# A change to a kernel

A Trainium2 kernel in Tile for eight cores. Each change is traced through the code before it is run; then its result is given, and at the end why.

## The inputs

From the reference program:

~~~python
kernel_name = 'mk_recurrent_d1_jaxref_r4_f74a61'
~~~

The reference program's inputs, by name, type and shape, before any split over the cores:

~~~text
L0_attn_x: bfloat16 [16, 512, 256]
L0_attn_W_down: bfloat16 [256, 128]
L0_attn_b_down: bfloat16 [128]
L0_attn_W_in: bfloat16 [128, 512]
L0_attn_conv_w: bfloat16 [256, 4]
L0_attn_conv_b: bfloat16 [256]
L0_attn_W_x: bfloat16 [256, 64]
L0_attn_W_dt: bfloat16 [32, 256]
L0_attn_b_dt: bfloat16 [256]
L0_attn_A_log: bfloat16 [256, 16]
L0_attn_D_skip: bfloat16 [256]
L0_attn_W_out: bfloat16 [256, 128]
L0_attn_ln_g: bfloat16 [128]
L0_attn_ln_b: bfloat16 [128]
L0_attn_W_up: bfloat16 [128, 256]
L0_attn_b_up: bfloat16 [256]
L0_ffn_gate: bfloat16 [256, 8]
L0_ffn_W1: bfloat16 [8, 256, 512]
L0_ffn_b1: bfloat16 [8, 512]
L0_ffn_W2: bfloat16 [8, 512, 256]
L0_ffn_b2: bfloat16 [8, 256]
~~~

## The kernel

This version passes the check below.

~~~python
from contextlib import ExitStack
from concourse import mybir, bass
from concourse.masks import make_identity
AF = mybir.ActivationFunctionType
Op = mybir.AluOpType
AX = mybir.AxisListType
BF = mybir.dt.bfloat16
F32 = mybir.dt.float32
ET = mybir.EngineType
D = 256
BD = 128
NST = 16
E = 8
H = 512
L = 512
NB = 2
T = NB * L
SEGS = ((0, 0, 512, 4, 512, 0), (1, 0, 384, 4, 384, 0), (1, 384, 128, 16, 130, 2))
UNITS = [(si, ng, d) for si, (_, _, _, gn, _, _) in enumerate(SEGS) for ng in range(NST // gn) for d in range(2)]
NU = len(UNITS)
ESET = "natural_log_exp_and_others"
def input_shard_spec():
    return {"L0_attn_x": (("core_a", "core_b", "hbm"), None, None)}
def kernel(tc, ins, outs):
    nc = tc.nc
    v, s, g, pe, sy = nc.vector, nc.scalar, nc.gpsimd, nc.tensor, nc.sync
    ins = {k: a[tuple(slice(None) for _ in a.shape)] for k, a in ins.items()}
    out = outs[0][:, :, :]
    P = "L0_attn_"
    xbc_d = nc.dram_tensor("xbc_d", (NB, 32, L), BF)
    gt_d = nc.dram_tensor("gt_d", (NB, E, L), BF)
    with ExitStack() as es:
        cp = es.enter_context(tc.sbuf_pool(name="const", bufs=1))
        wk = es.enter_context(tc.sbuf_pool(name="work", bufs=2))
        pp = es.enter_context(tc.psum_pool(name="ps", bufs=1))
        es.enter_context(tc.manual_schedule(engines={ET.PE, ET.Activation, ET.DVE, ET.Pool, ET.SP}))
        def mm(dtype=F32, shape=(128, 512)):
            return pp.tile(list(shape), dtype, name="mm", tag="mm", bufs=4)
        def dep(a, b):
            tc.add_manual_dep(a.ins, b.ins.name, mybir.DependencyInfo(mybir.DependencyClass.Sync, mybir.DependencyReason.DATA), reason="order")
        x_sb = cp.tile([128, 8, D], BF, name="x_sb")
        xsrc = ins[P + "x"].rearrange("b (j p) d -> p (b j) d", p=128)
        w_in = cp.tile([128, 512], BF, name="w_in")
        gate = cp.tile([128, 2, E], BF, name="gate")
        convw = wk.tile([128, 256, 4], BF, name="convw", tag="yz", bufs=1)
        w_down = cp.tile([128, 2, BD], BF, name="w_down")
        vec = cp.tile([128, 11], BF, name="vec")
        w_x = cp.tile([128, 2, 64], BF, name="w_x")
        w_dt = cp.tile([32, 256], BF, name="w_dt")
        alog = cp.tile([128, 2, NST], BF, name="alog")
        w1 = [cp.tile([128, 2, H], BF, name=f"w1_{e}") for e in range(E)]
        w2 = [cp.tile([128, 4, D], BF, name=f"w2_{e}") for e in range(E)]
        b1r = cp.tile([128, E, 128], BF, name="b1r")
        b2r = cp.tile([8, D], BF, name="b2r")
        w_out = cp.tile([128, 2, BD], BF, name="w_out")
        w_up = cp.tile([128, D], BF, name="w_up")
        w1s = ins["L0_ffn_W1"].rearrange("e (k p) h -> p e k h", p=128)
        w2s = ins["L0_ffn_W2"].rearrange("e (k p) d -> p e k d", p=128)
        def ld(o, i):
            sy.dma_start(out=o, in_=i)
        def load_expert(e):
            ld(w1[e][:], w1s[:, e])
            ld(w2[e][:], w2s[:, e])
        es.enter_context(nc.allow_non_contiguous_dma(reason="per-partition vectors"))
        for h in range(4):
            (sy if h % 2 == 0 else s).dma_start(out=x_sb[:, 2 * h:2 * h + 2, :], in_=xsrc[:, 2 * h:2 * h + 2, :])
        s.dma_start(out=w_in[:], in_=ins[P + "W_in"])
        s.dma_start(out=gate[:], in_=ins["L0_ffn_gate"].rearrange("(k p) e -> p k e", p=128))
        ld(w_down[:], ins[P + "W_down"].rearrange("(k p) m -> p k m", p=128))
        ld(vec[:, 0:1], ins[P + "b_down"].unsqueeze(1))
        ld(convw[:].rearrange("p d k -> p (d k)"), ins[P + "conv_w"].flatten().unsqueeze(0).to_broadcast([128, 1024]))
        ld(vec[:, 1:3], ins[P + "conv_b"].rearrange("(k p) -> p k", p=128))
        ld(w_x[:], ins[P + "W_x"].rearrange("(k p) m -> p k m", p=128))
        ld(w_dt[:], ins[P + "W_dt"])
        ld(vec[:, 3:5], ins[P + "b_dt"].rearrange("(k p) -> p k", p=128))
        ld(alog[:], ins[P + "A_log"].rearrange("(k p) n -> p k n", p=128))
        ld(vec[:, 5:7], ins[P + "D_skip"].rearrange("(k p) -> p k", p=128))
        b1v = ins["L0_ffn_b1"].rearrange("e (m h) -> m e h", m=4)
        for r in range(4):
            ld(b1r[32 * r:32 * r + 1], b1v[r:r + 1])
        ld(b2r[:], ins["L0_ffn_b2"])
        load_expert(0)
        load_expert(1)
        ld(vec[:, 7:8], ins[P + "ln_g"].unsqueeze(1))
        ld(vec[:, 8:9], ins[P + "ln_b"].unsqueeze(1))
        ld(vec[:, 9:11], ins[P + "b_up"].rearrange("(k p) -> p k", p=128))
        ld(w_out[:], ins[P + "W_out"].rearrange("(k p) m -> p k m", p=128))
        ld(w_up[:], ins[P + "W_up"])
        ident = cp.tile([128, 128], BF, name="ident")
        make_identity(nc, ident[:])
        ones = cp.tile([128, 512], BF, name="ones")
        eps = cp.tile([128, 1], F32, name="eps")
        mhalf = cp.tile([128, 4], F32, name="mhalf")
        hp = cp.tile([128, NB, 4 + L], BF, name="hp")
        inv128 = cp.tile([128, 128], BF, name="inv128")
        dA = [cp.tile([128, 2080], F32, name=f"dA{i}") for i in range(3)]
        junk = cp.tile([128, 1], F32, name="junk")
        v.memset(eps[:], 1e-5)
        v.memset(ones[:], 1.0)
        v.memset(mhalf[:], -0.5)
        v.memset(hp[:, :, 0:4], 0.0)
        v.memset(inv128[:], 1.0 / BD)
        for t in dA:
            v.memset(t[:, 0:2048].rearrange("p (n t) -> p n t", n=4)[:, :, 0:1], 0.0)
        s.activation(junk[:], eps[:], AF.Sqrt)
        def warm(n):
            w = mm()
            for _ in range(n):
                pe.matmul(w[:], lhsT=ones[:, 0:128], rhs=ones[:], start=True, stop=True)
        st = cp.tile([128, 8, 6], F32, name="st")
        mv = cp.tile([128, 8, 2], F32, name="mv")
        rstd = cp.tile([128, 8], F32, name="rstd")
        sd = cp.tile([128, 8], F32, name="sd")
        xn = wk.tile([128, 8, D], BF, name="xn", tag="hc", bufs=2)
        xnT = cp.tile([128, 2, T], BF, name="xnT")
        xT = wk.tile([128, 2, T], BF, name="xT", tag="hs", bufs=2)
        vecf = cp.tile([128, 11], F32, name="vecf")
        wk4 = cp.tile([128, 4, 256], BF, name="wk4")
        def transposes(src, j2):
            pt = mm(BF, (128, 2, 2, 128))
            for jj in range(2):
                for k in range(2):
                    pe.transpose(pt[:, k, jj, :], src[:, 2 * j2 + jj, 128 * k:128 * k + 128], ident[:])
            return pt
        def evac(eng, dst, j2, pt):
            o, i = dst[:, :, 256 * j2:256 * j2 + 256], pt[:].rearrange("p k j t -> p k (j t)")
            if eng is s:
                s.copy(o, i)
            else:
                v.tensor_copy(out=o, in_=i)
        def stats(*js):
            for j in js:
                v.bn_stats(out=st[:, j, :], in_=x_sb[:, j, :])
        def aggr(b):
            for j in range(4 * b, 4 * b + 4):
                v.bn_aggr(out=mv[:, j, :], in_=st[:, j, :])
        def norm(*js):
            for j in js:
                v.tensor_scalar(out=xn[:, j, :], in0=x_sb[:, j, :], scalar1=mv[:, j, 0:1], scalar2=rstd[:, j:j + 1],
                                op0=Op.subtract, op1=Op.mult)
        xc = cp.tile([128, 2, NB, L], BF, name="xc")
        zs = cp.tile([128, 2, NB, L], BF, name="zs")
        dt = cp.tile([128, 2, NB, L], BF, name="dt")
        dtx = cp.tile([128, 2, NB, L], BF, name="dtx")
        xd = cp.tile([64, NB, L], BF, name="xd")
        def down(b, eng):
            ph = mm()
            for k in range(2):
                pe.matmul(ph[:], lhsT=w_down[:, k, :], rhs=xnT[:, k, L * b:L * b + L], start=(k == 0), stop=(k == 1))
            if eng is s:
                s.activation(hp[:, b, 4:4 + L], ph[:], AF.Identity, bias=vecf[:, 0:1])
            else:
                v.tensor_scalar(out=hp[:, b, 4:4 + L], in0=ph[:], scalar1=vecf[:, 0:1], scalar2=None, op0=Op.add)
        def conv(b, d):
            pc = mm()
            for k in range(4):
                pe.matmul(pc[:], lhsT=wk4[:, k, 128 * d:128 * d + 128], rhs=hp[:, b, 1 + k:1 + k + L], start=(k == 0), stop=(k == 3))
            s.activation(xc[:, d, b, :], pc[:], AF.Silu, bias=vecf[:, 1 + d:2 + d])
        def zproj(b, d):
            pz = mm()
            pe.matmul(pz[:], lhsT=w_in[:, 256 + 128 * d:384 + 128 * d], rhs=hp[:, b, 4:4 + L], start=True, stop=True)
            s.activation(zs[:, d, b, :], pz[:], AF.Silu)
        def xproj(b):
            px = mm(F32, (64, 512))
            for d in range(2):
                pe.matmul(px[:], lhsT=w_x[:, d, :], rhs=xc[:, d, b, :], start=(d == 0), stop=(d == 1))
            v.tensor_copy(out=xd[:, b, :], in_=px[:])
            ld(xbc_d[b], xd[32:64, b, :])
        def dtproj(b):
            for d in range(2):
                pd = mm()
                pe.matmul(pd[:], lhsT=w_dt[:, 128 * d:128 * d + 128], rhs=xd[0:32, b, :], start=True, stop=True)
                s.activation(dt[:, d, b, :], pd[:], AF.Softplus, bias=vecf[:, 3 + d:4 + d])
        def dtxmul(b, d):
            v.tensor_tensor(out=dtx[:, d, b, :], in0=dt[:, d, b, :], in1=xc[:, d, b, :], op=Op.mult)
        cs = cp.tile([128, E], F32, name="cs")
        lgt = cp.tile([128, 8, E], F32, name="lgt")
        t8 = cp.tile([128, 8, E], F32, name="t8")
        u8 = cp.tile([128, 8, E], F32, name="u8")
        mx = cp.tile([128, 8, 8], F32, name="mx")
        sm = cp.tile([128, 8], F32, name="sm")
        gb = cp.tile([128, NB, 4, E], BF, name="gb")
        gbc = [cp.tile([128, E, L], BF, name=f"gbc{b}") for b in range(NB)]
        gT = cp.tile([8, NB, L], BF, name="gT")
        sel8 = cp.tile([8, 2, 128], BF, name="sel8")
        B8 = [128, 8, E]
        def logits(lg_ps, js):
            for j in js:
                for k in range(2):
                    pe.matmul(lg_ps[:, j, :], lhsT=xT[:, k, 128 * j:128 * j + 128], rhs=gate[:, k, :], start=(k == 0), stop=(k == 1))
        def gate1(lg_ps):
            v.tensor_copy(out=cs[:], in_=lg_ps[:, 8, :])
            v.tensor_tensor(out=t8[:], in0=mv[:, :, 0:1].to_broadcast(B8), in1=cs[:].unsqueeze(1).to_broadcast(B8), op=Op.mult)
            v.tensor_tensor(out=lgt[:], in0=lg_ps[:, 0:8, :], in1=t8[:], op=Op.subtract)
            v.tensor_tensor(out=lgt[:], in0=lgt[:], in1=rstd[:].unsqueeze(2).to_broadcast(B8), op=Op.mult)
            for j in range(8):
                v.max(out=mx[:, j, :], in_=lgt[:, j, :])
            v.tensor_tensor(out=t8[:], in0=lgt[:], in1=mx[:, :, 0:1].to_broadcast(B8), op=Op.subtract)
            v.tensor_tensor(out=lgt[:], in0=lgt[:], in1=mx[:, :, 1:2].to_broadcast(B8), op=Op.is_ge)
        def gate_tanh():
            s.activation(t8[:], t8[:], AF.Tanh, scale=0.5)
        def gate2():
            v.tensor_scalar(out=u8[:], in0=t8[:], scalar1=-1.0, scalar2=1.0, op0=Op.mult, op1=Op.add)
            v.reciprocal(out=u8[:], in_=u8[:])
            v.scalar_tensor_tensor(out=t8[:].rearrange("p a b -> p (a b)"), in0=t8[:].rearrange("p a b -> p (a b)"), scalar=1.0,
                                   in1=u8[:].rearrange("p a b -> p (a b)"), op0=Op.add, op1=Op.mult)
            v.reduce_sum(out=sm[:], in_=t8[:], axis=AX.X)
            v.reciprocal(out=sm[:], in_=sm[:])
            v.tensor_tensor(out=t8[:], in0=t8[:], in1=lgt[:], op=Op.mult)
            v.tensor_tensor(out=t8[:], in0=t8[:], in1=sm[:].unsqueeze(2).to_broadcast(B8), op=Op.mult)
            v.reduce_sum(out=sm[:], in_=t8[:], axis=AX.X)
            v.tensor_scalar(out=sm[:], in0=sm[:], scalar1=1e-12, scalar2=None, op0=Op.max)
            v.reciprocal(out=sm[:], in_=sm[:])
            v.tensor_tensor(out=gb[:].rearrange("p b j e -> p (b j) e"), in0=t8[:], in1=sm[:].unsqueeze(2).to_broadcast(B8), op=Op.mult)
        def gate3():
            gt_ps = mm(BF, (8, NB, L))
            for b in range(NB):
                for j in range(4):
                    pe.transpose(gt_ps[:, b, 128 * j:128 * j + 128], gb[:, b, j, :], ident[:])
            v.tensor_copy(out=gT[:], in_=gt_ps[:])
            ld(gt_d[:, :, :].rearrange("b e t -> e b t"), gT[:])
        def gate_pe(e):
            pg = mm()
            pe.matmul(pg[:], lhsT=sel8[:, e, :], rhs=gT[:, 0, :], start=True, stop=True)
            v.tensor_copy(out=gbc[0][:, e, :], in_=pg[:])
        def gate_bc(b, e0, e1):
            ld(gbc[b][:, e0:e1], gt_d[b, e0:e1].unsqueeze(0).to_broadcast([128, e1 - e0, L]))
        Am = cp.tile([128, 2, NST], F32, name="Am")
        diagD = cp.tile([128, 2, 128], BF, name="diagD")
        carry = cp.tile([128, 2, NST], BF, name="carry")
        ypsum = {}
        bcs = {}
        bxs = {}
        hts = {}
        hcs = {}
        def geo(u):
            si, ng, d = UNITS[u]
            b, t0, n, gn, w, pad = SEGS[si]
            return si, ng, d, b, t0, n, gn, w, pad
        def view(t, u):
            _, _, _, _, _, n, gn, w, pad = geo(u)
            return t[:, 0:gn * w].rearrange("p (n t) -> p n t", n=gn)
        def bcload(si, ng, which, i0=0, i1=None):
            b, t0, n, gn, w, pad = SEGS[si]
            i1 = i1 or gn
            key = (si, ng, which)
            if key not in bcs:
                bcs[key] = wk.tile([128, 2048], BF, name="bt" if which == 0 else "ct")
            o = bcs[key][:, 0:gn * n].rearrange("p (n t) -> p n t", n=gn)[:, i0:i1]
            n0 = 16 * which + ng * gn
            ld(o, xbc_d[b, n0 + i0:n0 + i1, t0:t0 + n].unsqueeze(0).to_broadcast([128, i1 - i0, n]))
        def bcview(si, ng, which):
            b, t0, n, gn, w, pad = SEGS[si]
            return bcs[(si, ng, which)][:, 0:gn * n].rearrange("p (n t) -> p n t", n=gn)
        def dazero(u):
            _, _, _, _, _, n, gn, w, pad = geo(u)
            v.memset(view(dA[u % 3], u)[:, :, 0:max(pad, 1)], 0.0)
        def exps(u, i0=0, i1=None):
            si, ng, d, b, t0, n, gn, w, pad = geo(u)
            o = view(dA[u % 3], u)
            c0 = 0 if pad else 1
            for i in range(i0, i1 or gn):
                s.activation(o[:, i, pad + c0:pad + n], dt[:, d, b, t0 + c0:t0 + n], AF.Exp, scale=Am[:, d, ng * gn + i:ng * gn + i + 1])
        def bmul(u, eng, i0=0, i1=None):
            si, ng, d, b, t0, n, gn, w, pad = geo(u)
            i1 = i1 or gn
            if i0 == 0:
                bxs[u] = wk.tile([128, 2080], BF, name="bx", bufs=3)
            eng.tensor_tensor(out=view(bxs[u], u)[:, i0:i1, pad:pad + n],
                              in0=dtx[:, d, b, t0:t0 + n].unsqueeze(1).to_broadcast([128, i1 - i0, n]),
                              in1=bcview(si, ng, 0)[:, i0:i1], op=Op.mult)
        def scan(u, i0=0, i1=None):
            si, ng, d, b, t0, n, gn, w, pad = geo(u)
            i1 = i1 or gn
            if i0 == 0:
                hts[u] = wk.tile([128, 2080], BF, name="ht")
                if pad:
                    v.tensor_copy(out=view(bxs[u], u)[:, :, 0:pad], in_=carry[:, d, :].unsqueeze(2).to_broadcast([128, NST, pad]))
            f = lambda t: t[:, i0 * w:i1 * w]
            v.tensor_tensor_scan(out=f(hts[u]), data0=f(dA[u % 3]), data1=f(bxs[u]), initial=0.0, op0=Op.mult, op1=Op.add)
        def keep(u):
            si, ng, d, b, t0, n, gn, w, pad = geo(u)
            if si == 1:
                v.tensor_copy(out=carry[:, d, ng * gn:ng * gn + gn], in_=view(hts[u], u)[:, :, n - 1])
        def cmul(u, i0=0, i1=None):
            si, ng, d, b, t0, n, gn, w, pad = geo(u)
            i1 = i1 or gn
            if i0 == 0:
                hcs[u] = wk.tile([128, 2048], BF, name="hc", tag="hc", bufs=2)
            o = hcs[u][:, 0:gn * n].rearrange("p (n t) -> p n t", n=gn)
            v.tensor_tensor(out=o[:, i0:i1], in0=view(hts[u], u)[:, i0:i1, pad:pad + n], in1=bcview(si, ng, 1)[:, i0:i1], op=Op.mult)
        def ysum(u, i0=0, i1=None):
            si, ng, d, b, t0, n, gn, w, pad = geo(u)
            i1 = i1 or gn
            if t0 == 0 and ng == 0 and i0 == 0:
                ypsum[(b, d)] = pp.tile([128, L], F32, name=f"y{d}", tag=f"y{d}")
            yp = ypsum[(b, d)][:, t0:t0 + n]
            if ng == 0 and i0 == 0:
                pe.matmul(yp, lhsT=diagD[:, d, :], rhs=xc[:, d, b, t0:t0 + n], start=True, stop=False)
            hv = hcs[u][:, 0:gn * n].rearrange("p (n t) -> p n t", n=gn)
            for i in range(i0, i1):
                pe.matmul(yp, lhsT=ident[:], rhs=hv[:, i, :], start=False, stop=(ng * gn + i == NST - 1))
        oacc = {}
        xgs = {}
        hss = {}
        rel = [None]
        def xgate(f, eng):
            b, e = f // E, f % E
            xgs[f] = wk.tile([128, 2, L], BF, name="xg")
            eng.tensor_tensor(out=xgs[f][:], in0=xnT[:, :, L * b:L * b + L],
                              in1=gbc[b][:, e, :].unsqueeze(1).to_broadcast([128, 2, L]), op=Op.mult)
        def ffn1(f):
            b, e = f // E, f % E
            hs = hss[f] = wk.tile([128, 4, L], BF, name="hs", tag="hs", bufs=2)
            ph = [mm() for _ in range(4)]
            for m in range(4):
                i = pe.matmul(ph[m][:], lhsT=b1r[32 * m:32 * m + 1, e, :], rhs=gbc[b][32 * m:32 * m + 1, e, :], start=True, stop=False)
                if rel[0] is not None:
                    dep(i, rel[0])
            for m in range(4):
                for k in range(2):
                    pe.matmul(ph[m][:], lhsT=w1[e][:, k, 128 * m:128 * m + 128], rhs=xgs[f][:, k, :], start=False, stop=(k == 1))
                rel[0] = s.activation(hs[:, m, :], ph[m][:], AF.Relu)
        def ffn2(f):
            b, e = f // E, f % E
            if e == 0:
                oacc[b] = [pp.tile([128, L], F32, name=f"oacc{dh}", tag=f"oacc{dh}") for dh in range(2)]
                for dh in range(2):
                    pe.matmul(oacc[b][dh][:], lhsT=b2r[:, 128 * dh:128 * dh + 128], rhs=gT[:, b, :], start=True, stop=False)
            for k in range(4):
                for dh in range(2):
                    pe.matmul(oacc[b][dh][:], lhsT=w2[e][:, k, 128 * dh:128 * dh + 128], rhs=hss[f][:, k, :],
                              start=False, stop=(e == E - 1 and k == 3))
        wo_c = cp.tile([128, 2, BD], BF, name="wo_c")
        wom = cp.tile([128, 2], F32, name="wom")
        wup_g = cp.tile([128, D], BF, name="wup_g")
        biasT = cp.tile([128, 2], F32, name="biasT")
        every = cp.tile([128, 8 * 4 * D], BF, name="every")
        def tail_weights():
            g.tensor_scalar(out=wup_g[:], in0=w_up[:], scalar1=vecf[:, 7:8], scalar2=None, op0=Op.mult)
            v.reduce_sum(out=wom[:], in_=w_out[:], axis=AX.X)
            v.tensor_scalar(out=wom[:], in0=wom[:], scalar1=1.0 / BD, scalar2=None, op0=Op.mult)
            for k in range(2):
                v.tensor_scalar(out=wo_c[:, k], in0=w_out[:, k], scalar1=wom[:, k:k + 1], scalar2=None, op0=Op.subtract)
        def tail_bias():
            pb = mm(F32, (128, 2))
            for dh in range(2):
                pe.matmul(pb[:, dh:dh + 1], lhsT=w_up[:, 128 * dh:128 * dh + 128], rhs=vec[:, 8:9], start=True, stop=True)
            v.tensor_tensor(out=biasT[:], in0=pb[:], in1=vecf[:, 9:11], op=Op.add)
        gsT = {}
        tl = {}
        def ffn_end(b):
            gsT[b] = wk.tile([128, 2, L], BF, name="gsT", bufs=1)
            for dh in range(2):
                s.activation(gsT[b][:, dh, :], oacc[b][dh][:], AF.Silu)
            s.preload_act_table_set(ESET)
        def fin_yz(si):
            b, t0, n = SEGS[si][0:3]
            tl[si] = dict(yz=wk.tile([128, 2, L], BF, name="yz", tag="yz", bufs=1))
            for d in range(2):
                v.tensor_tensor(out=tl[si]["yz"][:, d, 0:n], in0=ypsum[(b, d)][:, t0:t0 + n], in1=zs[:, d, b, t0:t0 + n], op=Op.mult)
        def fin_out(si):
            n, t = SEGS[si][2], tl[si]
            pm = mm()
            for d in range(2):
                pe.matmul(pm[:, 0:n], lhsT=wo_c[:, d, :], rhs=t["yz"][:, d, 0:n], start=(d == 0), stop=(d == 1))
            t["mc"] = wk.tile([128, L], BF, name="mc", bufs=1)
            t["sq"] = wk.tile([128, L], BF, name="sq", bufs=1)
            s.activation(t["sq"][:, 0:n], pm[:, 0:n], AF.Square)
            s.copy(t["mc"][:, 0:n], pm[:, 0:n])
        def fin_var(si):
            n, t = SEGS[si][2], tl[si]
            pv = mm()
            pe.matmul(pv[:, 0:n], lhsT=inv128[:], rhs=t["sq"][:, 0:n], start=True, stop=True)
            rs = wk.tile([128, L], F32, name="rs", bufs=1)
            s.activation(rs[:, 0:n], pv[:, 0:n], AF.Ln, bias=eps[:])
            s.activation(rs[:, 0:n], rs[:, 0:n], AF.Exp, scale=-0.5)
            t["mcn"] = wk.tile([128, L], BF, name="mcn", bufs=1)
            v.tensor_tensor(out=t["mcn"][:, 0:n], in0=t["mc"][:, 0:n], in1=rs[:, 0:n], op=Op.mult)
        def fin_up(si):
            (b, t0, n), t = SEGS[si][0:3], tl[si]
            t["pr"] = wk.tile([128, 2, L], BF, name="pr", bufs=1)
            for dh in range(2):
                pu = mm()
                pe.matmul(pu[:, 0:n], lhsT=wup_g[:, 128 * dh:128 * dh + 128], rhs=t["mcn"][:, 0:n], start=True, stop=True)
                v.scalar_tensor_tensor(out=t["pr"][:, dh, 0:n], in0=pu[:, 0:n], scalar=biasT[:, dh:dh + 1],
                                       in1=gsT[b][:, dh, t0:t0 + n], op0=Op.add, op1=Op.mult)
        def fin_tok(si):
            (b, t0, n), t = SEGS[si][0:3], tl[si]
            t["ob"] = wk.tile([128, 4, D], BF, name="ob", bufs=1)
            nj = n // 128
            for j0 in range(0, nj, 2):
                jn = min(2, nj - j0)
                po = mm(F32, (128, 2, D))
                for j in range(j0, j0 + jn):
                    for dh in range(2):
                        c = slice(128 * dh, 128 * dh + 128)
                        pe.matmul(po[:, j - j0, c], lhsT=ident[:], rhs=x_sb[:, 4 * b + t0 // 128 + j, c], start=True, stop=False)
                        pe.matmul(po[:, j - j0, c], lhsT=t["pr"][:, dh, 128 * j:128 * j + 128], rhs=ident[:],
                                  start=False, stop=True)
                s.copy(t["ob"][:, j0:j0 + jn, :], po[:, 0:jn, :])
        def ev_view(si):
            b, t0, n = SEGS[si][0:3]
            f = n // 128 * D
            o = 8 * (t0 // 128 * D)
            return every[:, o:o + 8 * f].rearrange("p (r f) -> p r f", r=8), f
        def exchange(cc, recv, si):
            ev, f = ev_view(si)
            cc.remote_dma_broadcast_einops(ev, tl[si]["ob"][:].rearrange("p j d -> p (j d)")[:, 0:f], remote_sem=recv, repeat="R p f -> S p R f")
            cc.wait_inc(recv, 16, acquire=[ev])
        def store(si):
            b, t0, n = SEGS[si][0:3]
            ev, f = ev_view(si)
            dst = out.rearrange("(r b) t d -> b r t d", b=NB)[b][:, t0:t0 + n, :].rearrange("r (j p) d -> p r j d", p=128)
            if n == 128:
                ld(dst[:, :, 0, :], ev)
            else:
                for r in range(8):
                    ld(dst[:, r], ev[:, r, :].rearrange("p (j d) -> p j d", d=D))
        warm(4)
        stats(0, 1)
        pts = [transposes(x_sb, 0)]
        stats(2, 3)
        pts.append(transposes(x_sb, 1))
        evac(s, xT, 0, pts[0])
        aggr(0)
        s.activation(sd[:, 0:4], mv[:, 0:4, 1], AF.Sqrt, bias=eps[:])
        evac(s, xT, 1, pts[1])
        stats(4)
        g.tensor_tensor(out=wk4[:], in0=w_in[:, 0:256].unsqueeze(1).to_broadcast([128, 4, 256]),
                        in1=convw[:].rearrange("p d k -> p k d"), op=Op.mult)
        g.tensor_copy(out=vecf[:, 0:5], in_=vec[:, 0:5])
        pts.append(transposes(x_sb, 2))
        v.reciprocal(out=rstd[:, 0:4], in_=sd[:, 0:4])
        norm(0, 1, 2, 3)
        warm(4)
        pts.append(transposes(xn, 0))
        evac(s, xnT, 0, pts[3])
        pts.append(transposes(xn, 1))
        evac(v, xnT, 1, pts[4])
        warm(1)
        down(0, s)
        stats(5, 6, 7)
        aggr(1)
        s.activation(sd[:, 4:8], mv[:, 4:8, 1], AF.Sqrt, bias=eps[:])
        s.preload_act_table_set("silu_and_others")
        v.reciprocal(out=rstd[:, 4:8], in_=sd[:, 4:8])
        for j in range(4, 8):
            g.tensor_scalar(out=xn[:, j, :], in0=x_sb[:, j, :], scalar1=mv[:, j, 0:1], scalar2=rstd[:, j:j + 1],
                            op0=Op.subtract, op1=Op.mult)
        lg_ps = pp.tile([128, 9, E], F32, name="lg", tag="y0")
        logits(lg_ps, range(0, 4))
        pts.append(transposes(x_sb, 3))
        evac(v, xT, 2, pts[2])
        evac(v, xT, 3, pts[5])
        conv(0, 0)
        conv(0, 1)
        logits(lg_ps, range(4, 8))
        for k in range(2):
            pe.matmul(lg_ps[:, 8, :], lhsT=ones[:, 0:128], rhs=gate[:, k, :], start=(k == 0), stop=(k == 1))
        gate1(lg_ps)
        xproj(0)
        for w in range(2):
            for i0 in (0, 2):
                bcload(0, 0, w, i0, i0 + 2)
        gate_tanh()
        s.preload_act_table_set("softplus")
        dtproj(0)
        s.preload_act_table_set(ESET)
        warm(4)
        gate2()
        dtxmul(0, 0)
        dtxmul(0, 1)
        g.tensor_copy(out=sel8[:], in_=ident[0:8, 0:2].unsqueeze(2).to_broadcast([8, 2, 128]))
        s.activation(Am[:], alog[:], AF.Exp)
        g.tensor_scalar(out=Am[:], in0=Am[:], scalar1=-1.0, scalar2=None, op0=Op.mult)
        gate3()
        exps(0)
        gate_pe(0)
        bmul(0, v, 0, 2)
        gate_pe(1)
        xgate(0, v)
        gate_bc(0, 2, 4)
        bmul(0, v, 2, 4)
        g.tensor_copy(out=vecf[:, 5:11], in_=vec[:, 5:11])
        for k in range(2):
            g.tensor_scalar(out=diagD[:, k], in0=ident[:], scalar1=vecf[:, 5 + k:6 + k], scalar2=None, op0=Op.mult)
        xgate(1, g)
        warm(3)
        scan(0, 0, 2)
        scan(0, 2, 4)
        bmul(1, v)
        bcload(0, 1, 0)
        load_expert(2)
        bcload(0, 1, 1)
        gate_bc(0, 4, 8)
        load_expert(3)
        PAIRS = [(0, k) for k in range(4)] + [(1, k) for k in range(4)] + [(2, 0)]
        dve_us = {0: 5.6, 1: 4.3, 2: 5.7}
        def mamba(u):
            if u % 2 == 0 and u // 2 + 2 < len(PAIRS):
                bcload(*PAIRS[u // 2 + 2], 0)
            if u == 0:
                exps(1)
            if u + 2 < NU:
                if u + 2 >= 8 and (u + 2 < 11 or u + 2 >= 16):
                    dazero(u + 2)
                exps(u + 2)
                bmul(u + 2, v if u + 2 == 4 else g)
            if u > 0:
                scan(u)
                cmul(u - 1)
                keep(u)
            if u % 2 == 0 and 0 < u // 2 and u // 2 + 1 < len(PAIRS):
                bcload(*PAIRS[u // 2 + 1], 1)
        def b1_norm():
            p2, p3 = transposes(xn, 2), transposes(xn, 3)
            evac(s, xnT, 2, p2)
            evac(s, xnT, 3, p3)
            down(1, s)
        def b1_conv():
            s.preload_act_table_set("silu_and_others")
            for d in range(2):
                conv(1, d)
            for d in range(2):
                zproj(0, d)
            s.preload_act_table_set(ESET)
        def b1_dt():
            s.preload_act_table_set("softplus")
            dtproj(1)
            s.preload_act_table_set(ESET)
        def b1_dtx():
            dtxmul(1, 0)
            dtxmul(1, 1)
        def b0_silu():
            s.preload_act_table_set("silu_and_others")
            for d in range(2):
                zproj(1, d)
            ffn_end(0)
        pieces = {0: [b1_norm], 1: [b1_conv], 2: [lambda: xproj(1)], 3: [b1_dt], 4: [b1_dtx, tail_weights], 5: [tail_bias]}
        def ffn(f, ys):
            ffn1(f)
            if f + 2 < 2 * E:
                xgate(f + 2, g)
            for u in ys:
                ysum(u)
            for p in pieces.get(f, []):
                p()
            if f > 0:
                ffn2(f - 1)
            if f == E:
                b0_silu()
            if f + 4 < E:
                load_expert(f + 4)
            if f == 1:
                gate_bc(1, 0, 4)
            if f == 3:
                gate_bc(1, 4, 8)
        tP, tD = 0.0, 4.5
        u = f = 0
        left = []
        while u < 16 or f < 2 * E:
            if f < 2 * E and (tP <= tD or u >= 16):
                ys = [k for k, t in left if t <= tP + 3.0]
                left = [(k, t) for k, t in left if t > tP + 3.0]
                ffn(f, ys)
                tP += 4.7 + 1.05 * len(ys) + (2.0 if f < 4 else 0)
                if 7 in ys:
                    fin_yz(0)
                    for i, p in enumerate((fin_out, fin_var, fin_up, fin_tok)):
                        pieces.setdefault(max(f + 1 + i, E - 1 + i), []).append(lambda p=p: p(0))
                f += 1
            else:
                mamba(u)
                if u > 0:
                    tD += dve_us[UNITS[u][0]]
                    left.append((u - 1, tD))
                u += 1
        assert max(pieces) < 2 * E, pieces.keys()
        with tc.collective(replica_groups=[list(range(8))], shared_outs=[every[:]], sems=1) as cc:
            exchange(cc, cc.sems[0], 0)
        store(0)
        ffn2(2 * E - 1)
        ffn_end(1)
        cmul(15)
        for k, _ in left:
            ysum(k)
        ysum(15)
        scan(16)
        fin_yz(1)
        fin_out(1)
        fin_var(1)
        cmul(16)
        ysum(16)
        scan(17, 0, 8)
        fin_up(1)
        fin_tok(1)
        with tc.collective(replica_groups=[list(range(8))], shared_outs=[every[:]], sems=2) as cc:
            exchange(cc, cc.sems[0], 1)
            store(1)
            scan(17, 8, 16)
            cmul(17, 0, 8)
            ysum(17, 0, 8)
            cmul(17, 8, 16)
            ysum(17, 8, 16)
            fin_yz(2)
            fin_out(2)
            fin_var(2)
            fin_up(2)
            fin_tok(2)
            exchange(cc, cc.sems[1], 2)
        store(2)
~~~

## The check

Each version is built for the chip and then run in the instruction-level simulator with its race detector on. The run must end, and the outputs must be finite and agree with the reference within bounds. A version can fail by a data race, a semaphore race, a deadlock, NaN or inf, wrong values, a read of memory that it has not written, or a refusal by the build. The simulator fills memory that was never written with NaN and refuses most reads of bytes that still belong to an earlier tile. Tile gives a tile its slot at its first write; tiles of one tag take their slots in the order in which the code first writes them, while other ready work may be reordered; a deadlock over slots is found when the kernel is built. The race detector takes semaphore waits and drains, with what follows from them, as order. Queue order serves between TensorE's matmuls and transposes, except in the row-tile case below; on another engine it does not order a compute instruction's write after an earlier compute instruction's read, whatever the distance. It also counts as data races, when nothing orders them, two engines on one PSUM bank and 32-partition quadrant, reads included; two matmuls from different row tiles of one tiling mode into one bank and quadrant; and two Pool instructions in which different Q7 cores both read or both write the same 16 partitions, the cores being counted from each operand's start partition. A wait on an engine's compute instruction covers its earlier compute instructions. Most reads of SBUF or PSUM bytes last written under another tensor's name are refused, padding included.

## Change 1, to the kernel above

~~~diff
--- before.py
+++ after.py
@@ -64,45 +64,43 @@
         es.enter_context(nc.allow_non_contiguous_dma(reason="per-partition vectors"))
         for h in range(4):
             (sy if h % 2 == 0 else s).dma_start(out=x_sb[:, 2 * h:2 * h + 2, :], in_=xsrc[:, 2 * h:2 * h + 2, :])
-        s.dma_start(out=w_in[:], in_=ins[P + "W_in"])
-        s.dma_start(out=gate[:], in_=ins["L0_ffn_gate"].rearrange("(k p) e -> p k e", p=128))
+        ld(alog[:], ins[P + "A_log"].rearrange("(k p) n -> p k n", p=128))
         ld(w_down[:], ins[P + "W_down"].rearrange("(k p) m -> p k m", p=128))
+        ld(w_in[:], ins[P + "W_in"])
+        ld(convw[:].rearrange("p d k -> p (d k)"), ins[P + "conv_w"].flatten().unsqueeze(0).to_broadcast([128, 1024]))
+        ld(gate[:], ins["L0_ffn_gate"].rearrange("(k p) e -> p k e", p=128))
         ld(vec[:, 0:1], ins[P + "b_down"].unsqueeze(1))
-        ld(convw[:].rearrange("p d k -> p (d k)"), ins[P + "conv_w"].flatten().unsqueeze(0).to_broadcast([128, 1024]))
         ld(vec[:, 1:3], ins[P + "conv_b"].rearrange("(k p) -> p k", p=128))
         ld(w_x[:], ins[P + "W_x"].rearrange("(k p) m -> p k m", p=128))
         ld(w_dt[:], ins[P + "W_dt"])
         ld(vec[:, 3:5], ins[P + "b_dt"].rearrange("(k p) -> p k", p=128))
-        ld(alog[:], ins[P + "A_log"].rearrange("(k p) n -> p k n", p=128))
-        ld(vec[:, 5:7], ins[P + "D_skip"].rearrange("(k p) -> p k", p=128))
+        load_expert(0)
         b1v = ins["L0_ffn_b1"].rearrange("e (m h) -> m e h", m=4)
         for r in range(4):
             ld(b1r[32 * r:32 * r + 1], b1v[r:r + 1])
         ld(b2r[:], ins["L0_ffn_b2"])
-        load_expert(0)
         load_expert(1)
-        ld(vec[:, 7:8], ins[P + "ln_g"].unsqueeze(1))
-        ld(vec[:, 8:9], ins[P + "ln_b"].unsqueeze(1))
-        ld(vec[:, 9:11], ins[P + "b_up"].rearrange("(k p) -> p k", p=128))
-        ld(w_out[:], ins[P + "W_out"].rearrange("(k p) m -> p k m", p=128))
-        ld(w_up[:], ins[P + "W_up"])
+        def load_late():
+            ld(vec[:, 5:7], ins[P + "D_skip"].rearrange("(k p) -> p k", p=128))
+            ld(vec[:, 7:8], ins[P + "ln_g"].unsqueeze(1))
+            ld(vec[:, 8:9], ins[P + "ln_b"].unsqueeze(1))
+            ld(vec[:, 9:11], ins[P + "b_up"].rearrange("(k p) -> p k", p=128))
+            ld(w_out[:], ins[P + "W_out"].rearrange("(k p) m -> p k m", p=128))
+            ld(w_up[:], ins[P + "W_up"])
         ident = cp.tile([128, 128], BF, name="ident")
         make_identity(nc, ident[:])
         ones = cp.tile([128, 512], BF, name="ones")
         eps = cp.tile([128, 1], F32, name="eps")
-        mhalf = cp.tile([128, 4], F32, name="mhalf")
         hp = cp.tile([128, NB, 4 + L], BF, name="hp")
         inv128 = cp.tile([128, 128], BF, name="inv128")
         dA = [cp.tile([128, 2080], F32, name=f"dA{i}") for i in range(3)]
-        junk = cp.tile([128, 1], F32, name="junk")
         v.memset(eps[:], 1e-5)
         v.memset(ones[:], 1.0)
-        v.memset(mhalf[:], -0.5)
         v.memset(hp[:, :, 0:4], 0.0)
         v.memset(inv128[:], 1.0 / BD)
         for t in dA:
             v.memset(t[:, 0:2048].rearrange("p (n t) -> p n t", n=4)[:, :, 0:1], 0.0)
-        s.activation(junk[:], eps[:], AF.Sqrt)
+        s.preload_act_table_set(ESET)
         def warm(n):
             w = mm()
             for _ in range(n):
@@ -179,10 +177,12 @@
         u8 = cp.tile([128, 8, E], F32, name="u8")
         mx = cp.tile([128, 8, 8], F32, name="mx")
         sm = cp.tile([128, 8], F32, name="sm")
+        s2 = cp.tile([128, 8], F32, name="s2")
         gb = cp.tile([128, NB, 4, E], BF, name="gb")
         gbc = [cp.tile([128, E, L], BF, name=f"gbc{b}") for b in range(NB)]
         gT = cp.tile([8, NB, L], BF, name="gT")
         sel8 = cp.tile([8, 2, 128], BF, name="sel8")
+        sel = cp.tile([64, 4, 128], BF, name="sel")
         B8 = [128, 8, E]
         def logits(lg_ps, js):
             for j in js:
@@ -205,11 +205,9 @@
             v.scalar_tensor_tensor(out=t8[:].rearrange("p a b -> p (a b)"), in0=t8[:].rearrange("p a b -> p (a b)"), scalar=1.0,
                                    in1=u8[:].rearrange("p a b -> p (a b)"), op0=Op.add, op1=Op.mult)
             v.reduce_sum(out=sm[:], in_=t8[:], axis=AX.X)
-            v.reciprocal(out=sm[:], in_=sm[:])
             v.tensor_tensor(out=t8[:], in0=t8[:], in1=lgt[:], op=Op.mult)
-            v.tensor_tensor(out=t8[:], in0=t8[:], in1=sm[:].unsqueeze(2).to_broadcast(B8), op=Op.mult)
-            v.reduce_sum(out=sm[:], in_=t8[:], axis=AX.X)
-            v.tensor_scalar(out=sm[:], in0=sm[:], scalar1=1e-12, scalar2=None, op0=Op.max)
+            v.reduce_sum(out=s2[:], in_=t8[:], axis=AX.X)
+            v.scalar_tensor_tensor(out=sm[:], in0=sm[:], scalar=1e-12, in1=s2[:], op0=Op.mult, op1=Op.max)
             v.reciprocal(out=sm[:], in_=sm[:])
             v.tensor_tensor(out=gb[:].rearrange("p b j e -> p (b j) e"), in0=t8[:], in1=sm[:].unsqueeze(2).to_broadcast(B8), op=Op.mult)
         def gate3():
@@ -217,12 +215,16 @@
             for b in range(NB):
                 for j in range(4):
                     pe.transpose(gt_ps[:, b, 128 * j:128 * j + 128], gb[:, b, j, :], ident[:])
-            v.tensor_copy(out=gT[:], in_=gt_ps[:])
+            v.tensor_copy(out=gT[:, 0, :], in_=gt_ps[:, 0, :])
+            s.copy(gT[:, 1, :], gt_ps[:, 1, :])
             ld(gt_d[:, :, :].rearrange("b e t -> e b t"), gT[:])
-        def gate_pe(e):
+        def gate_pe(e, eng):
             pg = mm()
             pe.matmul(pg[:], lhsT=sel8[:, e, :], rhs=gT[:, 0, :], start=True, stop=True)
-            v.tensor_copy(out=gbc[0][:, e, :], in_=pg[:])
+            if eng is s:
+                s.copy(gbc[0][:, e, :], pg[:])
+            else:
+                v.tensor_copy(out=gbc[0][:, e, :], in_=pg[:])
         def gate_bc(b, e0, e1):
             ld(gbc[b][:, e0:e1], gt_d[b, e0:e1].unsqueeze(0).to_broadcast([128, e1 - e0, L]))
         Am = cp.tile([128, 2, NST], F32, name="Am")
@@ -417,95 +419,103 @@
             else:
                 for r in range(8):
                     ld(dst[:, r], ev[:, r, :].rearrange("p (j d) -> p j d", d=D))
+        def rstd_of(b):
+            c = slice(4 * b, 4 * b + 4)
+            s.activation(sd[:, c], mv[:, c, 1], AF.Ln, bias=eps[:])
+            s.activation(rstd[:, c], sd[:, c], AF.Exp, scale=-0.5)
         warm(4)
         stats(0, 1)
         pts = [transposes(x_sb, 0)]
         stats(2, 3)
         pts.append(transposes(x_sb, 1))
+        s.activation(Am[:], alog[:], AF.Exp)
+        g.tensor_scalar(out=Am[:], in0=Am[:], scalar1=-1.0, scalar2=None, op0=Op.mult)
+        aggr(0)
+        rstd_of(0)
         evac(s, xT, 0, pts[0])
-        aggr(0)
-        s.activation(sd[:, 0:4], mv[:, 0:4, 1], AF.Sqrt, bias=eps[:])
         evac(s, xT, 1, pts[1])
         stats(4)
         g.tensor_tensor(out=wk4[:], in0=w_in[:, 0:256].unsqueeze(1).to_broadcast([128, 4, 256]),
                         in1=convw[:].rearrange("p d k -> p k d"), op=Op.mult)
         g.tensor_copy(out=vecf[:, 0:5], in_=vec[:, 0:5])
         pts.append(transposes(x_sb, 2))
-        v.reciprocal(out=rstd[:, 0:4], in_=sd[:, 0:4])
         norm(0, 1, 2, 3)
-        warm(4)
-        pts.append(transposes(xn, 0))
-        evac(s, xnT, 0, pts[3])
-        pts.append(transposes(xn, 1))
-        evac(v, xnT, 1, pts[4])
+        warm(3)
+        pts.append(transposes(x_sb, 3))
+        ptn = [transposes(xn, 0)]
+        evac(s, xnT, 0, ptn[0])
+        ptn.append(transposes(xn, 1))
+        evac(v, xnT, 1, ptn[1])
+        evac(s, xT, 2, pts[2])
         warm(1)
         down(0, s)
         stats(5, 6, 7)
+        lg_ps = pp.tile([128, 9, E], F32, name="lg", tag="y0")
+        logits(lg_ps, range(0, 6))
+        for k in range(2):
+            pe.matmul(lg_ps[:, 8, :], lhsT=ones[:, 0:128], rhs=gate[:, k, :], start=(k == 0), stop=(k == 1))
         aggr(1)
-        s.activation(sd[:, 4:8], mv[:, 4:8, 1], AF.Sqrt, bias=eps[:])
+        rstd_of(1)
         s.preload_act_table_set("silu_and_others")
-        v.reciprocal(out=rstd[:, 4:8], in_=sd[:, 4:8])
+        evac(v, xT, 3, pts[3])
         for j in range(4, 8):
             g.tensor_scalar(out=xn[:, j, :], in0=x_sb[:, j, :], scalar1=mv[:, j, 0:1], scalar2=rstd[:, j:j + 1],
                             op0=Op.subtract, op1=Op.mult)
-        lg_ps = pp.tile([128, 9, E], F32, name="lg", tag="y0")
-        logits(lg_ps, range(0, 4))
-        pts.append(transposes(x_sb, 3))
-        evac(v, xT, 2, pts[2])
-        evac(v, xT, 3, pts[5])
         conv(0, 0)
+        logits(lg_ps, range(6, 8))
         conv(0, 1)
-        logits(lg_ps, range(4, 8))
-        for k in range(2):
-            pe.matmul(lg_ps[:, 8, :], lhsT=ones[:, 0:128], rhs=gate[:, k, :], start=(k == 0), stop=(k == 1))
         gate1(lg_ps)
-        xproj(0)
-        for w in range(2):
-            for i0 in (0, 2):
-                bcload(0, 0, w, i0, i0 + 2)
         gate_tanh()
         s.preload_act_table_set("softplus")
+        xproj(0)
+        bcload(0, 0, 0)
         dtproj(0)
         s.preload_act_table_set(ESET)
-        warm(4)
+        g.tensor_copy(out=sel[:], in_=ident[0:64, 32:36].unsqueeze(2).to_broadcast([64, 4, 128]))
+        g.tensor_copy(out=sel8[:], in_=ident[0:8, 0:2].unsqueeze(2).to_broadcast([8, 2, 128]))
+        pbs = []
+        for i in range(4):
+            pb = pp.tile([128, L], F32, name="pb", tag=("y1", "oacc0", "oacc1", "mm")[i], bufs=(1, 1, 1, 4)[i])
+            pe.matmul(pb[:], lhsT=sel[:, i, :], rhs=xd[:, 0, :], start=True, stop=True)
+            pbs.append(pb)
+        warm(3)
         gate2()
         dtxmul(0, 0)
-        dtxmul(0, 1)
-        g.tensor_copy(out=sel8[:], in_=ident[0:8, 0:2].unsqueeze(2).to_broadcast([8, 2, 128]))
-        s.activation(Am[:], alog[:], AF.Exp)
-        g.tensor_scalar(out=Am[:], in0=Am[:], scalar1=-1.0, scalar2=None, op0=Op.mult)
         gate3()
+        bxs[0] = wk.tile([128, 2080], BF, name="bx", bufs=3)
+        def bx0(i):
+            v.tensor_tensor(out=bxs[0][:, 512 * i:512 * i + 512], in0=dtx[:, 0, 0, :], in1=pbs[i][:], op=Op.mult)
+        bx0(0)
+        gate_pe(0, v)
         exps(0)
-        gate_pe(0)
-        bmul(0, v, 0, 2)
-        gate_pe(1)
+        bx0(1)
         xgate(0, v)
-        gate_bc(0, 2, 4)
-        bmul(0, v, 2, 4)
-        g.tensor_copy(out=vecf[:, 5:11], in_=vec[:, 5:11])
-        for k in range(2):
-            g.tensor_scalar(out=diagD[:, k], in0=ident[:], scalar1=vecf[:, 5 + k:6 + k], scalar2=None, op0=Op.mult)
-        xgate(1, g)
         warm(3)
         scan(0, 0, 2)
+        bx0(2)
+        bx0(3)
+        dtxmul(0, 1)
         scan(0, 2, 4)
-        bmul(1, v)
+        gate_pe(1, s)
+        exps(1)
+        gate_bc(0, 2, 4)
+        bcload(0, 0, 1)
         bcload(0, 1, 0)
         load_expert(2)
         bcload(0, 1, 1)
         gate_bc(0, 4, 8)
+        load_late()
         load_expert(3)
+        xgate(1, g)
+        bmul(1, v)
         PAIRS = [(0, k) for k in range(4)] + [(1, k) for k in range(4)] + [(2, 0)]
         dve_us = {0: 5.6, 1: 4.3, 2: 5.7}
         def mamba(u):
             if u % 2 == 0 and u // 2 + 2 < len(PAIRS):
                 bcload(*PAIRS[u // 2 + 2], 0)
-            if u == 0:
-                exps(1)
             if u + 2 < NU:
                 if u + 2 >= 8 and (u + 2 < 11 or u + 2 >= 16):
                     dazero(u + 2)
-                exps(u + 2)
                 bmul(u + 2, v if u + 2 == 4 else g)
             if u > 0:
                 scan(u)
@@ -537,7 +547,11 @@
             for d in range(2):
                 zproj(1, d)
             ffn_end(0)
-        pieces = {0: [b1_norm], 1: [b1_conv], 2: [lambda: xproj(1)], 3: [b1_dt], 4: [b1_dtx, tail_weights], 5: [tail_bias]}
+        def late_consts():
+            g.tensor_copy(out=vecf[:, 5:11], in_=vec[:, 5:11])
+            for k in range(2):
+                g.tensor_scalar(out=diagD[:, k], in0=ident[:], scalar1=vecf[:, 5 + k:6 + k], scalar2=None, op0=Op.mult)
+        pieces = {0: [late_consts], 1: [b1_norm], 2: [b1_conv], 3: [lambda: xproj(1)], 4: [b1_dt], 5: [b1_dtx, tail_weights], 6: [tail_bias]}
         def ffn(f, ys):
             ffn1(f)
             if f + 2 < 2 * E:
@@ -556,9 +570,15 @@
                 gate_bc(1, 0, 4)
             if f == 3:
                 gate_bc(1, 4, 8)
-        tP, tD = 0.0, 4.5
+        tP, tD = 0.0, 5.0
         u = f = 0
         left = []
+        tS = {k: 0 for k in range(2)}
+        t = tD
+        for k in range(1, NU):
+            t += dve_us[UNITS[k][0]]
+            tS[k + 1] = t
+        nexp = 2
         while u < 16 or f < 2 * E:
             if f < 2 * E and (tP <= tD or u >= 16):
                 ys = [k for k, t in left if t <= tP + 3.0]
@@ -576,6 +596,12 @@
                     tD += dve_us[UNITS[u][0]]
                     left.append((u - 1, tD))
                 u += 1
+            while nexp < NU and nexp <= u + 1 and (tS[nexp] <= tP + 8.0 or u >= nexp):
+                exps(nexp)
+                nexp += 1
+        while nexp < NU:
+            exps(nexp)
+            nexp += 1
         assert max(pieces) < 2 * E, pieces.keys()
         with tc.collective(replica_groups=[list(range(8))], shared_outs=[every[:]], sems=1) as cc:
             exchange(cc, cc.sems[0], 0)
~~~

### Trace

1. The diff in order.
 - Loads: `w_in`, `gate` and `alog` move to the sync queue and are reordered; the later `vec`, `w_out` and `w_up` loads go into `load_late()`.
 - `mhalf` and `junk` are removed; the first table is now `ESET`.
 - New SBUF tiles: `s2` [128,8] and `sel` [64,4,128].
 - `gate2` has fewer operations. `gate3` splits the copy of `gt_ps` between VectorE and ScalarE. `gate_pe` takes an engine.
 - `rstd_of` replaces Sqrt and reciprocal with Ln and Exp. The prologue's transposes, evacuations and logits are reordered (tag `mm`, 4 slots; `lg` on `y0`).
 - Unit 0's B rows come from matmuls with `sel` into PSUM tiles on tags `y1`, `oacc0`, `oacc1`, `mm`; `bx0` writes `bxs[0]`.
 - `exps` leaves `mamba` and is issued from the main loop by `nexp`.
 - `pieces`: `late_consts` takes key 0, and every batch-1 stage moves up one `f`. `tD` starts at 5.0, formerly 4.5.

2. Prologue slots on `mm`. First writes run: warm, x0, x1, x2, warm, x3, xn0, xn1, warm, down. Could PE wait for a slot whose release waits on PE? If slots went in rotation, xn1 would reuse x2's slot, freed by `evac(s, xT, 2, pts[2])`; that stands right behind xn0's evacuation on ScalarE. `down` would then reuse x3's slot, freed by `evac(v, xT, 3, pts[3])`, which follows `stats(5, 6, 7)` and `aggr(1)`; neither needs `down`. No cycle appears.

3. Logits. `logits(lg_ps, range(0, 6))` reads `xT` columns 0 to 767, from evacuations 0, 1 and 2, all written above it. `range(6, 8)` reads the fourth, written by `evac(v, xT, 3, pts[3])` above. Both close on code order.

4. `gate2` algebra. Before, the gate was (t·m/S) / max(Σ(t·m)/S, 1e-12). Now it is t·m / max(1e-12·S, Σ(t·m)). These are equal for positive S.

5. `gt_ps` is 2 × 512 × 2 bytes = 2048 bytes, one bank, read by VectorE and by ScalarE on partitions 0 to 7. The Trainium skill's PSUM page says even two reads on one bank and quadrant collide. Tile serializes any same-bank pair of two engines within a tensor, so an ordering is added here.

6. The `sel` broadcast. `ident[0:64, 32:36]` gives `sel[k, i, :]` = 1 only at k = 32+i, so `pbs[i]` is row 32+i of `xd`, B row i. Tags `y1`, `oacc0`, `oacc1` keep one slot each and `mm` keeps four, so eight banks stand with `y0`. `bx0` takes one PSUM input and one SBUF input on VectorE, which is legal. It writes 512·i to 512·i+511 of `bxs[0]`, the layout `scan(0, …)` reads with w = 512. The fifth `mm` user after `pbs[3]` may wait for `bx0(3)`, which needs only earlier matmuls, ScalarE exponentials and VectorE work. This holds.

7. `nexp` loop. `exps(n)` needs `scan(n-3)` before it and `scan(n)` after it in code. The guard `nexp <= u + 1` means that scans through u-1 have been issued, so n-3 ≤ u-2 is covered. `u >= nexp` forces `exps(n)` before `mamba(n)`. `dazero(n)` is in `mamba(n-2)`, earlier than `exps(n)`. `tS` has keys 0 to 18. The buffer rotation closes.

8. `late_consts` at f = 0 writes `diagD` and `vecf[:, 5:11]`. The first `ysum` comes in `ffn(2)` and `tail_weights` at f = 5, so both are written first.

9. The shifted pieces remain. New keys: xproj(1) at 3, `b1_dt` at 4, `b1_dtx` at 5. Batch 1 enters `mamba` through `bcload(*PAIRS[u // 2 + 2], 0)`. At u = 4 the index is 4, `PAIRS[4]` = (1, 0), and `SEGS[1]` starts with b = 1, so that load reads `xbc_d[1]`. Is `mamba(4)` issued after `ffn(3)`? The interleaving by hand, from tP = 0, tD = 5.0:
 - 0 ≤ 5: `ffn(0)`, tP = 6.7.
 - 6.7 > 5: `mamba(0)`, tD unchanged.
 - 6.7 > 5: `mamba(1)`, tD = 10.6, left gets (0, 10.6).
 - 6.7 ≤ 10.6: `ffn(1)`; limit 9.7, ys empty; tP = 13.4.
 - 13.4 > 10.6: `mamba(2)`, tD = 16.2, left gets (1, 16.2).
 - 13.4 ≤ 16.2: `ffn(2)`; limit 16.4, ys = [0, 1]; tP = 13.4 + 4.7 + 2.1 + 2.0 = 22.2.
 - 22.2 > 16.2: `mamba(3)`, tD = 21.8.
 - 22.2 > 21.8: `mamba(4)`, with f still 3.

10. So `mamba(4)` precedes `ffn(3)`, and `pieces[3]` with `xproj(1)` has not been issued. The only writer of `xbc_d[1]` is `ld(xbc_d[b], xd[32:64, b, :])` in `xproj`, called so far only for b = 0. The load `ld(o, xbc_d[b, n0 + i0:n0 + i1, t0:t0 + n]…)` therefore comes first in code. Tile derives dependencies from the order of accesses, so it can order the later write after this read, never the reverse. Sync-queue order also places the load ahead.

11. Does the old version escape? With tD = 4.5 the totals are 10.1, 15.7, 21.3, and `ffn(2)` again precedes `mamba(4)`; but `xproj(1)` was at key 2, inside `ffn(2)`. The one-place shift removes that margin.

12. A second instance, continuing: `mamba(4)` gives tD = 27.4; `ffn(3)` with ys = [2] gives tP = 29.95; `mamba(5)` gives 33.0; `ffn(4)` with ys = [3] (limit 32.95) gives 35.7; then 35.7 > 33.0 runs `mamba(6)`. It issues `bmul(8, g)`, reading `dtx[:, 0, 1, 0:384]`, while `b1_dtx` waits at key 5. That half of `dtx` is unwritten too.

13. Ranking. The schedule is fixed by Python numbers, so the early `bcload` of `xbc_d[1]` is certain on every run: internal DRAM read before any write. The read of `dtx` follows later. NaN would only be the consequence of these reads. The forecast is a read of never-written memory.

Verdict before the run: it reads memory that it has not written, or goes out of bounds (chance of passing: 3 in 100).

### Result

The version produced NaN or inf.

~~~text
concourse.bass_interp.WorkerFailure: Worker process crashed during simulation: 1 (exit code 1), 2 (exit code 1), 3 (exit code 1), 4 (exit code 1), 5 (exit code 1), 6 (exit code 1), 7 (exit code 1), 8 (exit code 1)
Worker 1 raised bass_rust.NonfiniteError: xbc_d has 196608 nan elements, 100%
(The other workers' errors are in this exception's `raised`, and on stderr.)
~~~

## Trying a fix

Steps 9 to 12 found it. The 196608 NaN elements of `xbc_d` are 128·4·384, the broadcast read of `bcload(1, 0, 0)` in `mamba(4)`. The `pieces` line must issue `xproj(1)` by f = 2 and `b1_dtx` by f = 4; `late_consts` can share key 0.

~~~diff
--- before.py
+++ after.py
@@ -552,5 +552,5 @@
             for k in range(2):
                 g.tensor_scalar(out=diagD[:, k], in0=ident[:], scalar1=vecf[:, 5 + k:6 + k], scalar2=None, op0=Op.mult)
-        pieces = {0: [late_consts], 1: [b1_norm], 2: [b1_conv], 3: [lambda: xproj(1)], 4: [b1_dt], 5: [b1_dtx, tail_weights], 6: [tail_bias]}
+        pieces = {0: [late_consts, b1_norm], 1: [b1_conv], 2: [lambda: xproj(1)], 3: [b1_dt], 4: [b1_dtx, tail_weights], 5: [tail_bias]}
         def ffn(f, ys):
             ffn1(f)
~~~

The interleaving does not depend on the keys, so `xproj(1)` in `ffn(2)` now precedes `mamba(4)`, and `b1_dtx` in `ffn(4)` precedes `mamba(6)`, whose `bmul(8, g)` reads `dtx`. `b1_dt` in `ffn(3)` precedes `exps(8)`. No tile is added, and the stages return to keys that passed. The remaining risk is a second fault in the new prologue or late `exps` calls that the early NaN hid; none shows by reading. Chance of passing: 87 in 100.

The patched version passed the check.

The run confirms the cure (not run on a chip): `xproj(1)` is traced ahead of `mamba(4)` and `b1_dtx` ahead of `mamba(6)`, so Tile now derives the waits of these reads on their writers; no manual dependency or tile is added. It gives up one part of the change, the one-place delay of the batch-1 stages and of `tail_weights` and `tail_bias`. Moving only `xproj(1)` to key 2, after `b1_conv`, and `b1_dtx` to key 4, after `b1_dt`, would give up less; no run tested that, nor either move alone.

## Why change 1 failed

Tile takes its dependencies from the order in which the code traces accesses: a read traced before the buffer's only writer does not wait for it. Before the change, key 2 kept the projection ahead of the first load of batch 1.

On a chip. It would be harmed too (not run): the load precedes the projection, so units 8 and 9, which share this load, would use whatever DRAM held as their B rows.

The trace in hindsight. Steps 9 and 10 decided it, and recounting confirms every value of the hand run. All loads of segment 1 have the size in the message; only this one is issued before `xproj(1)`, so it was the one reported.

Step 6 miscounts: "The fifth `mm` user after `pbs[3]`". With four slots the fourth later user is the earliest that could need its slot: `warm(3)`, `gt_ps`, `gate_pe(0)`, then the `warm(3)` before `scan(0, 0, 2)`. Its conclusion still stands, since `bx0(3)` needs nothing from that `warm`.

Step 12's early `dtx` read recounts correctly (35.7 against 33.0), but the failing run stopped before it, so no message showed it. The patched version does not have it. Step 1 errs on `alog`: its load was already on the sync queue and only moved earlier there; `w_in` and `gate` did change queue. Step 13 names the right read, but the verdict missed the class of the result: the simulator reported that read as NaN in `xbc_d`.

To carry over. When a stage that writes a buffer is moved to a later key of a schedule driven by computed times, run the interleaving by hand with the new start values and check that each writer is still issued before the first read of what it writes, prefetching loads included.
